# A change to a kernel

A Trainium2 kernel in raw Bass. Each change is traced through the code before it is run; then its result is given, and at the end why.

## The inputs

The reference program's inputs, by name, type and shape:

~~~text
x: float32 [128, 128, 128]
adj: float32 [128, 128, 128]
nodemask: float32 [128, 128]
L0_gnn_W1: float32 [5, 128, 256]
L0_gnn_b1: float32 [5, 256]
L0_gnn_W2: float32 [5, 256, 128]
L0_gnn_b2: float32 [5, 128]
L0_gnn_fusion_w: float32 [5]
L0_ffn_Wg: float32 [8, 128]
L0_ffn_bg: float32 [8]
L0_ffn_W1: float32 [8, 512, 128]
L0_ffn_b1: float32 [8, 512]
L0_ffn_W2: float32 [8, 128, 512]
L0_ffn_b2: float32 [8, 128]
L1_gnn_W: float32 [128, 128]
L1_gnn_b: float32 [128]
L1_ffn_sW1: float32 [128, 128]
L1_ffn_sb1: float32 [128]
L1_ffn_sW2: float32 [128, 128]
L1_ffn_sb2: float32 [128]
L1_ffn_sW3: float32 [128, 128]
L1_ffn_sb3: float32 [128]
L1_ffn_eW1: float32 [4, 128, 128]
L1_ffn_eb1: float32 [4, 128]
L1_ffn_eW2: float32 [4, 128, 64]
L1_ffn_eb2: float32 [4, 64]
L1_ffn_eW3: float32 [4, 64, 128]
L1_ffn_eb3: float32 [4, 128]
L1_ffn_gW: float32 [128, 4]
L1_ffn_gb: float32 [4]
~~~

## The kernel

This version passes the check below. Parts that the changes do not touch are left out, as marked.

~~~python
import numpy as np
import concourse.bass as bass
from concourse import mybir
from contextlib import ExitStack
F32 = mybir.dt.float32
F16 = mybir.dt.float16
F32R = mybir.dt.float32r
I32 = mybir.dt.int32
ALU = mybir.AluOpType
ACT = mybir.ActivationFunctionType
AX = mybir.AxisListType
P = 128
B = 128
N = P
D = P
R = 4
W = R * P
GROUPS = [list(range(25)), [0, 1, 2, 3, 4, 5, 6, 7, 8], [0, 9, 10, 11, 12, 13, 14], [6, 7, 8, 12, 13, 14],
          [3, 4, 5, 9, 10, 11]]
GN = [len(g) for g in GROUPS]
GPT = [P // n for n in GN]
GB = [-(-(-(-B // k)) // R) for k in GPT]
GOFF = [sum(GN[:g]) for g in range(len(GROUPS))]
GR = sum(GN)
NGB = sum(GB)
GHID = 256
E0 = 8
H0 = 512
HC = H0 // P
# ... lines 30 to 36 left out
GWID = GHID + 2 * D + 2 + D
BIG = -3.0e38
def consts():
    i = np.arange(P)
    ident = np.eye(P, dtype=np.float32)
# ... lines 42 to 45 left out
    before = (i[:, None] < i[None, :]).astype(np.float32)
# ... lines 47 to 51 left out
        np.broadcast_to(np.arange(P, dtype=np.float32), (P, P)),
# ... lines 53 to 57 left out
        np.broadcast_to(np.arange(P, dtype=np.float32), (P, P)),
# ... lines 59 to 69 left out
def build(nc, x_tok, x_grp, a_grp, w_grp, fus, wg, bg, w_exp, a_t, w_gcn, b_gcn, mask_t,
          w_s, b_s, e_w1, e_w2, e_w3, b_e, b_out, gw, gb, cf_d, ch_d, sel_d, selp_d, out):
    xln_d = nc.dram_tensor("xln_scratch", (B * N, D), F32, kind="Internal").ap()
    y_d = nc.dram_tensor("expert_rows_scratch", (NTP * TILE, D), F32, kind="Internal").ap()
    c_d = [nc.dram_tensor(f"group_rows_scratch{g}", (GB[g] * R * GPT[g] * GN[g], D), F32, kind="Internal").ap()
           for g in range(len(GROUPS))]
    top = ExitStack()
    with top:
        def alloc(ctx, name, shape, dt=F32):
            return ctx.enter_context(nc.sbuf_tensor(name, shape, dt))
        def bank(ctx, name, shape, dt=F32):
            return ctx.enter_context(nc.psum_tensor(name, shape, dt))
        def sem(name):
            return top.enter_context(nc.semaphore(name))
        def pair(name):
            return [sem(name + "_even"), sem(name + "_odd")]
        def turns(eng, n, body):
            body(0, 0, True, False)
            body(0, 1, True, True)
            with eng.Fori(2, n - 1, 2) as i:
                body(i, 0, True, True)
                body(i, 1, True, True)
            body(n, 0, False, True)
        def turns3(eng, n, body):
            body(0, 0, True, False, False)
            body(0, 1, True, True, False)
            with eng.Fori(2, n - 1, 2) as i:
                body(i, 0, True, True, True)
                body(i, 1, True, True, True)
            body(n, 0, False, True, True)
            body(n, 1, False, False, True)
# ... lines 101 to 104 left out
        ident = cf[:, CF_ID:CF_ID + P]
        pos_i = alloc(top, "pos_i", [P, 2, B], I32)
        prob = alloc(top, "prob", [P, 2, B])
        ids = alloc(top, "ids", [P, NCOL], I32)
        texp = alloc(top, "texp", [P, NTP], I32)
        x_loaded = sem("x_loaded")
        half_set = sem("half_set")
# ... lines 112 to 118 stand in the diff
            fe = alloc(ctx, "fe", [P, 5])
            fm = alloc(ctx, "fm", [P, 4])
            wb = alloc(ctx, "wb", [P, NGB])
            st = [alloc(ctx, f"st{p}", [P, R, 6]) for p in range(2)]
            mv = [alloc(ctx, f"mv{p}", [P, R, 2]) for p in range(2)]
            pre = [alloc(ctx, f"pre{p}", [P, 2 * R]) for p in range(2)]
            root = [alloc(ctx, f"root{p}", [P, 2 * R]) for p in range(2)]
            nz = [alloc(ctx, f"nz{p}", [P, R]) for p in range(2)]
            dinv = [alloc(ctx, f"dinv{p}", [P, R]) for p in range(2)]
# ... lines 128 to 137 stand in the diff
            p_deg = bank(ctx, "p_deg", [P, 512])
            p_y = bank(ctx, "p_y", [P, R, D])
            p_t = bank(ctx, "p_t", [P, R, D])
            p_h = [bank(ctx, f"p_h{c}", [P, W]) for c in range(2)]
            p_z = bank(ctx, "p_z", [P, R, D])
            p_o = bank(ctx, "p_o", [P, R, D])
            c_loaded = sem("g_consts_loaded")
            loaded = pair("g_loaded")
# ... lines 146 to 152 stand in the diff
            pre_s = sem("g_pre_s")
            pre_ready = sem("g_pre_ready")
            root_done = sem("g_root_done")
            dinv_s = sem("g_dinv_s")
            xs_ready = sem("g_xs_ready")
            y_done = sem("g_y_done")
            ys_ready = sem("g_ys_ready")
            t_done = sem("g_t_done")
            yt_ready = sem("g_yt_ready")
            h_done = sem("g_h_done")
            ht_ready = sem("g_ht_ready")
# ... lines 164 to 170 stand in the diff
            batch_of = [(g, b) for g in range(len(GROUPS)) for b in range(GB[g])]
            with nc.Block() as block:
                @block.sync
                def _(sp):
                    sp.dma_start(cf[:, :], cf_d).then_inc(c_loaded, 16)
                    sp.dma_start(ch[:, :], ch_d).then_inc(c_loaded, 16)
# ... lines 177 to 204 stand in the diff
                @block.gpsimd
# ... lines 206 to 286 stand in the diff
                    dve.wait_ge(c_loaded, 48)
                    nc.vector.reduce_max(fm[:, 0:1], fw[:, :], AX.X).then_inc(fus_s, 1)
                    dve.wait_ge(fus_s, 1)
                    nc.vector.tensor_scalar(fe[:, :], fw[:, :], fm[:, 0:1], None, ALU.subtract).then_inc(fus_s, 1)
# ... lines 291 to 295 left out
                    nc.vector.tensor_scalar(fw[:, :], fe[:, :], fm[:, 2:3], None, ALU.mult).then_inc(fus_s, 1)
                    dve.wait_ge(fus_s, 5)
                    for g in range(len(GROUPS)):
                        a = sum(GB[:g])
# ... lines 300 to 316 stand in the diff
                                last = nc.vector.bn_aggr(mv[p][:, k, :], st[p][:, k, :])
# ... lines 318 to 367 stand in the diff
            ct = [alloc(ctx, f"ct{p}", [GR, R, D]) for p in range(2)]
            sel = alloc(ctx, "sel", [GR, P])
            wgt = alloc(ctx, "wgt", [P, E0])
            st = [alloc(ctx, f"gst{p}", [P, R, 6]) for p in range(2)]
# ... lines 372 to 375 left out
            xt = [alloc(ctx, f"gxt{p}", [P, W]) for p in range(2)]
            p_sel = [bank(ctx, f"p_sel{p}", [P, R, D]) for p in range(2)]
            p_t = bank(ctx, "p_gt", [P, R, D])
            NB = B // R
            c_loaded = sem("r_consts_loaded")
            loaded = pair("r_loaded")
# ... lines 382 to 385 left out
            pre_ready = sem("r_pre_ready")
            root_done = sem("r_root_done")
            xl_ready = sem("r_xl_ready")
            t_done = sem("r_t_done")
            xt_ready = sem("r_xt_ready")
            stored = pair("r_stored")
            with nc.Block() as block:
                @block.sync
                def _(sp):
                    sp.dma_start(sel[:, :], sel_d).then_inc(c_loaded, 16)
                    sp.dma_start(wgt[:, :], wg).then_inc(c_loaded, 16)
                    def load(j, p):
                        for g in range(len(GROUPS)):
                            src = c_d[g][0:B * GN[g], :].rearrange("(b n) d -> n b d", n=GN[g])
                            sp.dma_start(ct[p][GOFF[g]:GOFF[g] + GN[g], :, :], src[:, bass.ds(R * j, R), :])\
                              .then_inc(loaded[p], 16)
                    def store(j, p):
                        sp.wait_ge(xl_ready, j + 1)
                        sp.dma_start(xln_d.rearrange("(b n) d -> n b d", n=N)[:, bass.ds(R * j, R), :],
                                     xl[p][:, :, :]).then_inc(stored[p], 16)
                    load(0, 0)
                    load(1, 1)
                    with sp.Fori(0, NB - 3, 2) as i:
                        for p in range(2):
                            sp.wait_ge(sel_done, i + p + 1)
                            load(i + p + 2, p)
# ... lines 412 to 414 left out
                    for p in range(2):
                        sp.wait_ge(stored[p], 8 * NB + 1)
                @block.gpsimd
                def _(pool):
                    with pool.Fori(0, NB - 1, 2) as i:
                        for p in range(2):
                            pool.wait_ge(pre_ready, i + p + 1)
# ... lines 422 to 424 left out
                def _(act):
                    def body(i, p, front, back):
                        j = i + p
                        if back:
                            act.wait_ge(t_done, j)
                            nc.scalar.activation(xt[1 - p][:, :], p_t[:, :, :].rearrange("p r d -> p (r d)"), ACT.Copy)\
                              .then_inc(xt_ready, 1)
                    turns(act, NB, body)
                @block.tensor
                def _(pe):
                    def body(i, p, front, back):
                        j = i + p
                        q = 1 - p
                        if front:
                            pe.wait_ge(loaded[p], 40 * i + 80)
                            if not (isinstance(j, int) and j < 2):
                                pe.wait_ge(x1_ready, j - 1)
                            nc.tensor.matmul(p_sel[p][:, :, :].rearrange("p r d -> p (r d)"), sel[:, :],
                                             ct[p][:, :, :].rearrange("p r d -> p (r d)"),
                                             start=True, stop=True).then_inc(sel_done, 1)
                        if back:
                            pe.wait_ge(xl_ready, j)
                            for k in range(R):
                                last = nc.tensor.transpose(p_t[:, k, :], xl[q][:, k, :], ident)
                            last.then_inc(t_done, 1)
                            pe.wait_ge(xt_ready, j)
                            for k in range(R):
                                nc.tensor.matmul(p_lg[:, bass.ds((j - 1) * (R * E0) + k * E0, E0)],
                                                 xt[q][:, k * P:(k + 1) * P], wgt[:, :],
                                                 start=True, stop=True)
                    pe.wait_ge(c_loaded, 32)
                    turns(pe, NB, body)
                @block.vector
                def _(dve):
                    dve.sem_inc(stored[0], 1)
                    dve.sem_inc(stored[1], 1)
                    def body(i, p, front, back):
                        j = i + p
                        q = 1 - p
                        if front:
                            rows = xtok[:, bass.ds(R * j, R), :]
                            dve.wait_ge(sel_done, j + 1)
                            nc.vector.tensor_tensor(rows, rows, p_sel[p][:, :, :], ALU.add).then_inc(x1_ready, 1)
                        if back:
                            dve.wait_ge(root_done, j)
                            dve.wait_ge(stored[q], 8 * i + 1 if p else 8 * i - 15)
                            for k in range(R):
                                last = nc.vector.tensor_scalar(xl[q][:, k, :], xtok[:, bass.ds(R * (j - 1) + k, 1), :],
                                                               mv[q][:, k, 0:1], root[q][:, k:k + 1],
                                                               ALU.subtract, ALU.mult)
                            last.then_inc(xl_ready, 1)
                        if front:
                            dve.wait_ge(x1_ready, j + 1)
                            dve.sem_inc(passed, 1)
                            for k in range(R):
                                last = nc.vector.bn_stats(st[p][:, k, :], xtok[:, bass.ds(R * j + k, 1), :])
                            last.then_inc(stat_s, 1)
                            dve.wait_ge(stat_s, j + 1)
                            dve.sem_inc(passed, 1)
                            for k in range(R):
                                last = nc.vector.bn_aggr(mv[p][:, k, :], st[p][:, k, :])
                            last.then_inc(mv_s, 1)
                            dve.wait_ge(mv_s, j + 1)
                            nc.vector.tensor_scalar(pre[p][:, :], mv[p][:, :, 1], 1e-5, None, ALU.add)\
                              .then_inc(pre_ready, 1)
                    turns(dve, NB, body)
        with ExitStack() as ctx:
# ... lines 492 to 525 left out
            c_loaded = sem("s_consts_loaded")
# ... lines 527 to 539 left out
            with nc.Block() as block:
                @block.sync
                def _(sp):
                    sp.dma_start(bgs[:, :], bg).then_inc(c_loaded, 16)
# ... lines 544 to 582 left out
                def _(dve):
# ... lines 584 to 590 left out
                    dve.wait_ge(c_loaded, 16)
# ... lines 592 to 677 left out
        with ExitStack() as ctx:
# ... lines 679 to 682 left out
            ht = [alloc(ctx, f"eht{p}", [P, HC, W]) for p in range(2)]
            yt = [alloc(ctx, f"eyt{p}", [P, W]) for p in range(2)]
# ... lines 685 to 687 left out
            p_h = [bank(ctx, f"p_eh{c}", [P, W]) for c in range(HC)]
            p_y = [bank(ctx, f"p_ey{p}", [P, W]) for p in range(2)]
# ... lines 690 to 693 left out
            w_loaded = sem("e_w_loaded")
# ... lines 695 to 700 left out
            ht_ready = sem("e_ht_ready")
            y_done = sem("e_y_done")
            yt_ready = sem("e_yt_ready")
            yo_done = sem("e_yo_done")
            yo_ready = sem("e_yo_ready")
            stored = pair("e_stored")
            with nc.Block() as block:
                @block.sync
                def _(sp):
                    sp.dma_start(wall[:, :, :], w_exp).then_inc(w_loaded, 16)
                    dst = y_d.rearrange("(t p) d -> p t d", p=P)
# ... lines 712 to 754 left out
                def _(pe):
# ... lines 756 to 760 left out
                    def up(j, p, c):
                        nc.tensor.matmul(p_h[c][:, :], w1(p, c), xt[p][:, :], start=True, stop=True).then_inc(h_done, 1)
                    def down(j, p, c):
                        pe.wait_ge(ht_ready, HC * j + c + 1)
                        last = nc.tensor.matmul(p_y[p][:, :], w2(p, c), ht[p][:, c, :], start=(c == 0),
                                                stop=(c == HC - 1))
                        if c == HC - 1:
                            last.then_inc(y_done, 1)
                    def transpose_y(j, p):
                        pe.wait_ge(yt_ready, j + 1)
# ... lines 771 to 805 left out
                def _(dve):
                    dve.sem_inc(stored[0], 1)
                    dve.sem_inc(stored[1], 1)
# ... lines 809 to 812 left out
                    def rows(i, p):
                        j = i + p
                        dve.wait_ge(y_done, j + 1)
                        nc.vector.tensor_scalar(yt[p][:, :], p_y[p][:, :], wc[p][:, CB1 + HC:CB1 + HC + 1], None,
                                                ALU.add).then_inc(yt_ready, 1)
                    def turned(i, p):
                        j = i + p
                        dve.wait_ge(yo_done, j + 1)
                        dve.wait_ge(stored[p], 8 * i + 1)
                        nc.vector.tensor_copy(yo[p][:, :, :], p_yo[:, :, :]).then_inc(yo_ready, 1)
                    dve.wait_ge(w_loaded, 16)
                    take(0, 0)
                    take(1, 1)
                    with dve.Fori(0, NTP - 3, 2) as i:
                        for p in range(2):
                            rows(i, p)
                            dve.wait_ge(yt_ready, i + p + 1)
# ... lines 830 to 834 left out
        with ExitStack() as ctx:
# ... lines 836 to 844 left out
            be = alloc(ctx, "be", [P, E1 + 2])
# ... lines 846 to 868 left out
            he = [alloc(ctx, f"he{e}", [P, W]) for e in range(E1)]
# ... lines 870 to 877 left out
            p_h = [bank(ctx, f"p_lh{k}", [P, W]) for k in range(2)]
            p_t = bank(ctx, "p_lt", [P, R, D])
# ... lines 880 to 886 left out
            c_loaded = sem("l_consts_loaded")
# ... lines 888 to 893 left out
            a_ready = sem("l_a_ready")
            x2_ready = sem("l_x2_ready")
            deg_done = sem("l_deg_done")
            pre_ready = [sem(f"l_pre_ready{k}") for k in range(2)]
# ... lines 898 to 905 left out
            t_done = sem("l_t_done")
# ... lines 907 to 924 left out
            stored = pair("l_stored")
            SX = 17
            NC = 13
            with nc.Block() as block:
                @block.sync
                def _(sp):
                    def load(j, p):
                        sp.dma_start(at[p][:, :, :], a_t[:, bass.ds(R * j, R), :]).then_inc(a_loaded[p], 16)
                    def store(j, p):
                        sp.wait_ge(out_ready, j + 2)
                        sp.dma_start(out.rearrange("b n d -> n b d")[:, bass.ds(R * j, R), :], outx[p][:, :, :])\
                          .then_inc(stored[p], 16)
                    load(0, 0)
                    load(1, 1)
                    for dst, src in ((wgcn[:, :], w_gcn), (bgcn[:, :], b_gcn), (maskt[:, :], mask_t),
# ... lines 940 to 942 left out
                        sp.dma_start(dst, src).then_inc(c_loaded, 16)
# ... lines 944 to 954 left out
                    for p in range(2):
                        sp.wait_ge(stored[p], 8 * NB + 1)
                @block.gpsimd
                def _(pool):
                    def gather(j, p):
                        nc.gpsimd.tensor_copy(idx[p][:, :, :], pos_i[:, :, bass.ds(R * j, R)]).then_inc(idx_ready, 1)
                        pool.wait_ge(idx_ready, j + 1)
                        pool.sem_inc(passed, 1)
# ... lines 963 to 968 left out
                    def plus_one(j, p, n):
                        pool.wait_ge(a_loaded[p], n)
                        nc.gpsimd.tensor_tensor(at[p][:, :, :], at[p][:, :, :],
                                                ident.unsqueeze(1).to_broadcast([P, R, P]), ALU.add)\
                          .then_inc(a_ready, 1)
                    def roots(n, k):
                        pool.wait_ge(pre_ready[k], n)
# ... lines 976 to 985 left out
                    with pool.Fori(1, NB - 4, 2) as i:
# ... lines 987 to 1004 left out
                def _(act):
                    act.sem_inc(stored[0], 1)
                    act.sem_inc(stored[1], 1)
                    act.wait_ge(c_loaded, 16 * NC)
                    act.wait_ge(set_, 2)
                    def relu(c, u, dst, bias):
                        act.wait_ge(h_done, 8 * c + u + 1)
                        nc.scalar.activation(dst, p_h[u % 2][:, :], ACT.Relu, bias=bias).then_inc(h_ready, 1)
                    def normalise(j, k, scale):
                        act.wait_ge(nb_ready[k], j + 1)
                        act.sem_inc(passed, 1)
                        for r in range(R):
                            last = nc.scalar.activation(
                                xn[k][:, r, :], xtok[:, bass.ds(R * j + r, 1), :].rearrange("p a d -> p (a d)"),
                                ACT.Identity, scale=scale[:, r:r + 1], bias=nb[k][:, r:r + 1])
                        last.then_inc(xn_ready[k], 1)
                    def body(i, p, first, middle, back):
                        j = i + p
                        if middle:
                            act.wait_ge(t_done, 2 * j - 1)
                            nc.scalar.activation(x3t[:, :], flat(p_t), ACT.Copy).then_inc(x3t_ready, 1)
                        if back:
                            relu(j - 2, 0, he[0][:, :], be[:, 0:1])
# ... lines 1028 to 1040 stand in the diff
                            relu(j - 2, 4, hs[0][:, :], bs[:, 0:1])
                            relu(j - 2, 5, rp[0][:, :], be[:, E1:E1 + 1])
                            relu(j - 2, 6, rp[1][:, :], be[:, E1 + 1:E1 + 2])
                            relu(j - 2, 7, hs[1][:, :], bs[:, 1:2])
                            act.wait_ge(ct_done, j - 1)
                            nc.scalar.activation(cwt[0:3 * R * E1, :], p_sm[0:3 * R * E1, CT:CT + P], ACT.Copy)\
                              .then_inc(cwt_ready, 1)
                        if middle:
                            normalise(j - 1, 1, root[1])
                            act.wait_ge(t_done, 2 * j)
                            nc.scalar.activation(x4t[:, :], flat(p_t), ACT.Copy).then_inc(x4t_ready, 1)
                        if first:
                            normalise(j, 0, rd)
                    turns3(act, NB, body)
                @block.tensor
                def _(pe):
                    def product(c, u, mms):
                        pe.wait_ge(h_ready, 8 * c + u + 1)
                        for dst, lhs, rhs in mms:
                            last = nc.tensor.matmul(dst, lhs, rhs, start=True, stop=True)
                        last.then_inc(h_done, 1)
                    def spread(dst, pair_):
                        for k in range(R):
                            last = nc.tensor.matmul(dst[:, k, :], selp[:, k, pair_, :], cwt[0:2 * R * E1, :],
                                                    start=True, stop=True)
                        last.then_inc(cb_done, 1)
                    def up(c, e):
                        product(c, e, [(p_h[e % 2][:, :], w1[:, e, :], x4t[:, :])])
                    def second(c, u, pair_):
                        a = 2 * pair_
                        product(c, u, [(p_h[u % 2][0:64, :], w2[:, a, :], he[a][:, :]),
                                       (p_h[u % 2][64:128, :], w2[:, a + 1, :], he[a + 1][:, :])])
                    def body(i, p, first, middle, back):
# ... lines 1074 to 1076 left out
                        if middle:
                            pe.wait_ge(xn_ready[0], j)
                            for k in range(R):
                                last = nc.tensor.transpose(p_t[:, k, :], xn[0][:, k, :], ident)
                            last.then_inc(t_done, 1)
                        if back:
                            up(c, 0)
                        if middle:
# ... lines 1085 to 1089 left out
                        if first:
                            if back:
                                pe.wait_ge(sx, SX * c + 1)
                            pe.wait_ge(a_ready, j + 1)
                            for k in range(R):
                                last = nc.tensor.matmul(p_sm[:, k:k + 1], at[p][:, k, :], ones[:, :],
                                                        start=True, stop=True)
# ... lines 1097 to 1103 stand in the diff
                                last = nc.tensor.matmul(p_ag[:, k, :], at[q][:, k, :], gg[:, k, :],
# ... lines 1105 to 1110 stand in the diff
                            second(c, 5, 0)
                            second(c, 6, 1)
                            product(c, 7, [(p_h[1][:, :], ws[:, P:2 * P], hs[0][:, :])])
                            pe.wait_ge(cw_ready, j - 1)
                            nc.tensor.transpose(p_sm[:, CT:CT + P],
                                                cws[:, :, :, :].rearrange("p c r e -> p (c r e)").bitcast(F32),
                                                ident).then_inc(ct_done, 1)
# ... lines 1118 to 1126 left out
                        if middle:
                            pe.wait_ge(xn_ready[1], j)
                            for k in range(R):
                                last = nc.tensor.transpose(p_t[:, k, :], xn[1][:, k, :], ident)
                            last.then_inc(t_done, 1)
# ... lines 1132 to 1138 left out
                        if middle:
# ... lines 1140 to 1145 left out
                    pe.wait_ge(c_loaded, 16 * NC)
                    turns3(pe, NB, body)
                @block.vector
                def _(dve):
                    dve.sem_inc(h_ready, 2)
                    dve.sem_inc(out_ready, 1)
# ... lines 1152 to 1158 left out
                    dve.wait_ge(c_loaded, 16 * NC)
# ... lines 1160 to 1175 left out
                    def body(i, p, first, middle, back):
# ... lines 1177 to 1262 left out
                        if first:
                            dve.wait_ge(x2_ready, 2 * j + 2)
                            dve.sem_inc(passed, 1)
# ... lines 1266 to 1275 left out
                        if middle:
                            dve.wait_ge(gr_ready, j)
                            batch = xtok[:, bass.ds(R * b, R), :]
                            nc.vector.tensor_tensor(batch, batch, gr[:, :, :], ALU.add).then_inc(x3_ready, 1)
# ... lines 1280 to 1284 left out
                        if middle:
                            dve.wait_ge(x3_ready, j)
                            dve.sem_inc(passed, 1)
# ... lines 1288 to 1307 left out
                        if middle:
                            dve.wait_ge(ln[1], 2 * j - 1)
                            dve.sem_inc(passed, 1)
# ... lines 1311 to 1318 left out
                        if middle:
                            dve.wait_ge(ln[1], 2 * j)
                            nc.vector.tensor_scalar(pre[1][:, 0:R], mv[1][:, :, 1], 1e-5, None, ALU.add)\
                              .then_inc(pre_ready[1], 1)
# ... lines 1323 to 1337 left out
                        if first:
                            dve.wait_ge(ln[0], 2 * j + 1)
                            dve.sem_inc(passed, 1)
# ... lines 1341 to 1347 left out
                        if first:
                            dve.wait_ge(ln[0], 2 * j + 2)
                            nc.vector.tensor_scalar(pre[0][:, 0:R], mv[0][:, :, 1], 1e-5, None, ALU.add)\
                              .then_inc(pre_ready[0], 1)
                        if middle:
                            dve.wait_ge(root_done[1], j)
                            nc.vector.scalar_tensor_tensor(nb[1][:, :], mv[1][:, :, 0], -1.0, root[1][:, 0:R],
                                                           ALU.mult, ALU.mult).then_inc(nb_ready[1], 1)
# ... lines 1356 to 1365 left out
                        if first:
# ... lines 1367 to 1372 left out
                            nc.vector.scalar_tensor_tensor(nb[0][:, :], mv[0][:, :, 0], -1.0, rd[:, :],
                                                           ALU.mult, ALU.mult).then_inc(nb_ready[0], 1)
# ... lines 1375 to 1380 left out
def layout(x, adj, nodemask, L0_gnn_W1, L0_gnn_b1, L0_gnn_W2, L0_gnn_b2, L0_gnn_fusion_w, L0_ffn_Wg, L0_ffn_bg,
# ... lines 1382 to 1387 left out
    a_grp = np.zeros((NGB, P, R, P), f)
    w_grp = np.zeros((NGB, P, GWID), f)
    j = 0
    for g, nodes in enumerate(GROUPS):
        n, per = GN[g], GPT[g]
        for b in range(GB[g]):
            for k in range(R):
                first = (b * R + k) * per
# ... lines 1396 to 1408 left out
        np.zeros((P, E0, 1), f)], axis=2)
# ... lines 1410 to 1439 left out
~~~

## The check

Each version is built for the chip and then run in the instruction-level simulator with its race detector on. The run must end, and the outputs must be finite and agree with the reference within bounds. A version can fail by a data race, a semaphore race, a deadlock, NaN or inf, wrong values, a read of memory that it has not written, or a refusal by the build. The simulator fills memory that was never written with NaN and refuses most reads of bytes that still belong to an earlier tile.

## Change 1, to the kernel above

~~~diff
--- before.py
+++ after.py
@@ -112,7 +112,9 @@
         passed = sem("passed")
         with ExitStack() as ctx:
             xg = [alloc(ctx, f"xg{p}", [P, R, D]) for p in range(2)]
+            ar = [alloc(ctx, f"ar{p}", [P, R, P]) for p in range(2)]
             ag = [alloc(ctx, f"ag{p}", [P, R, P]) for p in range(2)]
+            ah = [alloc(ctx, f"ah{p}", [P, R, P]) for p in range(2)]
             wj = [alloc(ctx, f"wj{p}", [P, GWID]) for p in range(2)]
             ones = alloc(ctx, "ones", [P, 1])
             fw = alloc(ctx, "fw", [P, 5])
@@ -128,10 +130,10 @@
             dsc = [alloc(ctx, f"dsc{p}", [P, R]) for p in range(2)]
             wdi = [alloc(ctx, f"wdi{p}", [P, R]) for p in range(2)]
             xs = [alloc(ctx, f"xs{p}", [P, R, D]) for p in range(2)]
-            ys = [alloc(ctx, f"ys{p}", [P, R, D]) for p in range(2)]
-            yt = [alloc(ctx, f"yt{p}", [P, W]) for p in range(2)]
-            ht = [alloc(ctx, f"ht{p}", [P, 2, W]) for p in range(2)]
-            zs = [alloc(ctx, f"zs{p}", [P, R, D]) for p in range(2)]
+            ys = alloc(ctx, "ys", [P, R, D])
+            yt = alloc(ctx, "yt", [P, W])
+            ht = alloc(ctx, "ht", [P, 2, W])
+            zs = alloc(ctx, "zs", [P, R, D])
             b2w = [alloc(ctx, f"b2w{p}", [P, D]) for p in range(2)]
             os_ = [alloc(ctx, f"os{p}", [P, R, D]) for p in range(2)]
             orl = [alloc(ctx, f"orl{p}", [P, R, D]) for p in range(2)]
@@ -146,7 +148,10 @@
             set_ = sem("g_set")
             fus_exp = sem("g_fus_exp")
             fus_s = sem("g_fus_steps")
-            a_ready = sem("g_a_ready")
+            w_loaded = pair("g_w_loaded")
+            ag_ready = sem("g_ag_ready")
+            ah_ready = sem("g_ah_ready")
+            b2_s = sem("g_b2_s")
             deg_done = sem("g_deg_done")
             stat_s = sem("g_stat_s")
             mv_s = sem("g_mv_s")
@@ -164,7 +169,6 @@
             z_done = sem("g_z_done")
             zs_ready = sem("g_zs_ready")
             o_done = sem("g_o_done")
-            os_s = sem("g_os_s")
             os_ready = sem("g_os_ready")
             orl_ready = sem("g_orl_ready")
             stored = pair("g_stored")
@@ -177,28 +181,29 @@
                     sp.dma_start(fw[:, :], fus).then_inc(c_loaded, 16)
                     def load(j):
                         sp.dma_start(xg[j % 2][:, :, :], x_grp[j]).then_inc(loaded[j % 2], 16)
-                        sp.dma_start(ag[j % 2][:, :, :], a_grp[j]).then_inc(loaded[j % 2], 16)
-                        sp.dma_start(wj[j % 2][:, :], w_grp[j]).then_inc(loaded[j % 2], 16)
+                        sp.dma_start(ar[j % 2][:, :, :], a_grp[j]).then_inc(loaded[j % 2], 16)
+                    def store(j):
+                        g, b = batch_of[j]
+                        rows = GPT[g] * GN[g]
+                        dst = c_d[g][b * R * rows:(b + 1) * R * rows, :].rearrange("(k r) d -> r k d", r=rows)
+                        sp.wait_ge(orl_ready, j + 1)
+                        sp.dma_start(dst, orl[j % 2][0:rows, :, :]).then_inc(stored[j % 2], 16)
                     load(0)
                     load(1)
-                    for j, (g, b) in enumerate(batch_of):
-                        if j % 2 == 0:
+                    for j in range(NGB + 3):
+                        if j >= 3:
+                            store(j - 3)
+                        if j < NGB:
+                            if j >= 2:
+                                sp.wait_ge(z_done, j - 1)
+                            sp.dma_start(wj[j % 2][:, :], w_grp[j]).then_inc(w_loaded[j % 2], 16)
+                        if j % 2 == 0 and j < NGB:
                             n = B * j // NGB, B * (j + 2) // NGB
                             sp.dma_start(xtok[:, n[0]:n[1], :], x_tok[:, n[0]:n[1], :]).then_inc(x_loaded, 16)
-                        if j >= 1:
-                            sp.wait_ge(orl_ready, j)
-                            pg, pb = batch_of[j - 1]
-                            rows = GPT[pg] * GN[pg]
-                            dst = c_d[pg][pb * R * rows:(pb + 1) * R * rows, :].rearrange("(k r) d -> r k d", r=rows)
-                            sp.dma_start(dst, orl[(j - 1) % 2][0:rows, :, :]).then_inc(stored[(j - 1) % 2], 16)
-                            if j + 1 < NGB:
-                                sp.wait_ge(o_done, j)
-                                load(j + 1)
-                    sp.wait_ge(orl_ready, NGB)
-                    pg, pb = batch_of[-1]
-                    rows = GPT[pg] * GN[pg]
-                    dst = c_d[pg][pb * R * rows:(pb + 1) * R * rows, :].rearrange("(k r) d -> r k d", r=rows)
-                    sp.dma_start(dst, orl[(NGB - 1) % 2][0:rows, :, :]).then_inc(stored[(NGB - 1) % 2], 16)
+                        if j + 2 < NGB:
+                            sp.wait_ge(xs_ready, j + 1)
+                            sp.wait_ge(ah_ready, j + 1)
+                            load(j + 2)
                     sp.wait_ge(stored[0], 16 * (NGB // 2) + 1)
                     sp.wait_ge(stored[1], 16 * (NGB // 2) + 1)
                     sp.wait_ge(x_loaded, 16 * (NGB // 2))
@@ -206,81 +211,93 @@
                 def _(pool):
                     nc.gpsimd.memset(mhalf[:, :], -0.5).then_inc(half_set, 1)
                     pool.wait_ge(half_set, 1)
-                    with pool.Fori(0, NGB - 1, 2) as i:
-                        for p in range(2):
-                            pool.wait_ge(pre_ready, i + p + 1)
+                    pool.wait_ge(c_loaded, 48)
+                    plus = ident.unsqueeze(1).to_broadcast([P, R, P])
+                    def body(i, p, first, middle, back):
+                        j = i + p
+                        if first:
+                            pool.wait_ge(loaded[p], 16 * i + 32)
+                            if middle:
+                                pool.wait_ge(y_done, j)
+                            nc.gpsimd.tensor_tensor(ag[p][:, :, :], ar[p][:, :, :], plus, ALU.add)\
+                              .then_inc(ag_ready, 1)
+                            pool.wait_ge(pre_ready, j + 1)
                             nc.gpsimd.tensor_tensor(root[p][:, :], pre[p][:, :], mhalf[:, :], ALU.pow)\
                               .then_inc(root_done, 1)
+                            if back:
+                                pool.wait_ge(o_done, j - 1)
+                            nc.gpsimd.tensor_tensor(ah[p][:, :, :], ar[p][:, :, :], plus, ALU.add)\
+                              .then_inc(ah_ready, 1)
+                    turns3(pool, NGB, body)
                 @block.scalar
                 def _(act):
                     act.sem_inc(stored[0], 1)
                     act.sem_inc(stored[1], 1)
                     act.wait_ge(fus_s, 2)
                     nc.scalar.activation(fe[:, :], fe[:, :], ACT.Exp).then_inc(fus_exp, 1)
-                    def body(i, p, front, back):
+                    def body(i, p, first, middle, back):
                         j = i + p
                         q = 1 - p
-                        if back:
+                        if middle:
+                            act.wait_ge(t_done, j)
+                            nc.scalar.activation(yt[:, :], p_t[:, :, :].rearrange("p r d -> p (r d)"), ACT.Copy)\
+                              .then_inc(yt_ready, 1)
                             for c in range(2):
                                 act.wait_ge(h_done, 2 * j + c - 1)
-                                nc.scalar.activation(ht[q][:, c, :], p_h[c][:, :], ACT.Relu,
+                                nc.scalar.activation(ht[:, c, :], p_h[c][:, :], ACT.Relu,
                                                      bias=wj[q][:, GHID + 2 * D + c:GHID + 2 * D + c + 1])\
                                   .then_inc(ht_ready, 1)
-                        if front:
-                            act.wait_ge(t_done, j + 1)
-                            nc.scalar.activation(yt[p][:, :], p_t[:, :, :].rearrange("p r d -> p (r d)"), ACT.Copy)\
-                              .then_inc(yt_ready, 1)
                         if back:
                             act.wait_ge(os_ready, j)
-                            act.wait_ge(stored[q], 8 * i + 1 if p else 8 * i - 15)
-                            nc.scalar.activation(orl[q][:, :, :], os_[q][:, :, :], ACT.Relu).then_inc(orl_ready, 1)
-                    turns(act, NGB, body)
+                            act.wait_ge(stored[p], 8 * i - 15)
+                            nc.scalar.activation(orl[p][:, :, :], os_[p][:, :, :], ACT.Relu).then_inc(orl_ready, 1)
+                    turns3(act, NGB, body)
                 @block.tensor
                 def _(pe):
-                    def body(i, p, front, back):
+                    def body(i, p, first, middle, back):
                         j = i + p
                         q = 1 - p
-                        if front:
-                            pe.wait_ge(a_ready, j + 1)
+                        if middle:
+                            pe.wait_ge(xs_ready, j)
+                            for k in range(R):
+                                last = nc.tensor.matmul(p_y[:, k, :], ag[q][:, k, :], xs[q][:, k, :],
+                                                        start=True, stop=True)
+                            last.then_inc(y_done, 1)
+                        if back:
+                            pe.wait_ge(ht_ready, 2 * j - 2)
+                            for k in range(R):
+                                for c in range(2):
+                                    last = nc.tensor.matmul(p_z[:, k, :], ht[:, c, k * P:(k + 1) * P],
+                                                            wj[p][:, GHID + c * D:GHID + (c + 1) * D],
+                                                            start=(c == 0), stop=(c == 1))
+                            last.then_inc(z_done, 1)
+                        if first:
+                            pe.wait_ge(ag_ready, j + 1)
                             for k in range(R):
                                 last = nc.tensor.matmul(p_deg[:, k:k + 1], ag[p][:, k, :], ones[:, :],
                                                         start=True, stop=True)
                             last.then_inc(deg_done, 1)
-                        if back:
+                        if middle:
+                            pe.wait_ge(ys_ready, j)
+                            for k in range(R):
+                                last = nc.tensor.transpose(p_t[:, k, :], ys[:, k, :], ident)
+                            last.then_inc(t_done, 1)
+                        if back:
+                            pe.wait_ge(zs_ready, j - 1)
+                            pe.wait_ge(os_ready, j - 1)
+                            for k in range(R):
+                                last = nc.tensor.matmul(p_o[:, k, :], ah[p][:, k, :], zs[:, k, :],
+                                                        start=True, stop=True)
+                            last.then_inc(o_done, 1)
+                        if middle:
+                            pe.wait_ge(w_loaded[q], 8 * i + 16 if p else 8 * i)
                             pe.wait_ge(yt_ready, j)
                             for c in range(2):
-                                nc.tensor.matmul(p_h[c][:, :], wj[q][:, c * P:(c + 1) * P], yt[q][:, :],
+                                nc.tensor.matmul(p_h[c][:, :], wj[q][:, c * P:(c + 1) * P], yt[:, :],
                                                  start=True, stop=True).then_inc(h_done, 1)
-                        if front:
-                            pe.wait_ge(xs_ready, j + 1)
-                            for k in range(R):
-                                last = nc.tensor.matmul(p_y[:, k, :], ag[p][:, k, :], xs[p][:, k, :],
-                                                        start=True, stop=True)
-                            last.then_inc(y_done, 1)
-                        if back:
-                            pe.wait_ge(ht_ready, 2 * j)
-                            for k in range(R):
-                                for c in range(2):
-                                    last = nc.tensor.matmul(p_z[:, k, :], ht[q][:, c, k * P:(k + 1) * P],
-                                                            wj[q][:, GHID + c * D:GHID + (c + 1) * D],
-                                                            start=(c == 0), stop=(c == 1))
-                            last.then_inc(z_done, 1)
-                        if front:
-                            pe.wait_ge(ys_ready, j + 1)
-                            for k in range(R):
-                                last = nc.tensor.transpose(p_t[:, k, :], ys[p][:, k, :], ident)
-                            last.then_inc(t_done, 1)
-                        if back:
-                            pe.wait_ge(zs_ready, j)
-                            if not (isinstance(j, int) and j < 2):
-                                pe.wait_ge(os_s, j - 1)
-                            for k in range(R):
-                                last = nc.tensor.matmul(p_o[:, k, :], ag[q][:, k, :], zs[q][:, k, :],
-                                                        start=True, stop=True)
-                            last.then_inc(o_done, 1)
                     pe.wait_ge(set_, 1)
                     pe.wait_ge(c_loaded, 48)
-                    turns(pe, NGB, body)
+                    turns3(pe, NGB, body)
                 @block.vector
                 def _(dve):
                     nc.vector.memset(ones[:, :], 1.0).then_inc(set_, 1)
@@ -300,17 +317,21 @@
                         last = nc.vector.tensor_copy(wb[:, a:a + GB[g]], fw[:, g:g + 1].to_broadcast([P, GB[g]]))
                     last.then_inc(fus_s, 1)
                     dve.wait_ge(fus_s, 6)
-                    def body(i, p, front, back):
+                    dve.sem_inc(os_ready, 1)
+                    def body(i, p, first, middle, back):
                         j = i + p
                         q = 1 - p
-                        if front:
-                            dve.wait_ge(loaded[p], 24 * i + 48)
-                            nc.vector.tensor_tensor(ag[p][:, :, :], ag[p][:, :, :],
-                                                    ident.unsqueeze(1).to_broadcast([P, R, P]), ALU.add)\
-                              .then_inc(a_ready, 1)
+                        if first:
+                            dve.wait_ge(loaded[p], 16 * i + 32)
                             for k in range(R):
                                 last = nc.vector.bn_stats(st[p][:, k, :], xg[p][:, k, :])
                             last.then_inc(stat_s, 1)
+                        if middle:
+                            dve.wait_ge(y_done, j)
+                            nc.vector.tensor_tensor(ys[:, :, :], p_y[:, :, :],
+                                                    dinv[q][:, :].unsqueeze(2).to_broadcast([P, R, D]), ALU.mult)\
+                              .then_inc(ys_ready, 1)
+                        if first:
                             dve.wait_ge(stat_s, j + 1)
                             dve.sem_inc(passed, 1)
                             for k in range(R):
@@ -318,50 +339,50 @@
                             last.then_inc(mv_s, 1)
                             dve.wait_ge(mv_s, j + 1)
                             nc.vector.tensor_scalar(pre[p][:, 0:R], mv[p][:, :, 1], 1e-5, None, ALU.add)
+                        if back:
+                            dve.wait_ge(z_done, j - 1)
+                            nc.vector.tensor_tensor(zs[:, :, :], p_z[:, :, :],
+                                                    dinv[p][:, :].unsqueeze(2).to_broadcast([P, R, D]), ALU.mult)\
+                              .then_inc(zs_ready, 1)
+                        if first:
                             dve.wait_ge(deg_done, j + 1)
                             nc.vector.tensor_scalar(nz[p][:, :], p_deg[:, 0:R], 0.0, None, ALU.is_equal)\
                               .then_inc(pre_s, 1)
                             dve.wait_ge(pre_s, j + 1)
                             nc.vector.tensor_tensor(pre[p][:, R:2 * R], p_deg[:, 0:R], nz[p][:, :], ALU.add)\
                               .then_inc(pre_ready, 1)
-                        if front:
                             nc.vector.tensor_scalar(nz[p][:, :], nz[p][:, :], -1.0, 1.0, ALU.mult, ALU.add)\
                               .then_inc(dinv_s, 1)
-                            dve.wait_ge(dinv_s, 4 * j + 1)
+                        if middle:
+                            dve.wait_ge(w_loaded[q], 8 * i + 16 if p else 8 * i)
+                            if back:
+                                dve.wait_ge(os_ready, j - 1)
+                            nc.vector.tensor_scalar(wdi[q][:, :], dinv[q][:, :], wb[:, bass.ds(j - 1, 1)], None,
+                                                    ALU.mult)
+                            nc.vector.tensor_scalar(b2w[q][:, :], wj[q][:, GWID - D:GWID], wb[:, bass.ds(j - 1, 1)],
+                                                    None, ALU.mult).then_inc(b2_s, 1)
+                        if first:
+                            dve.wait_ge(dinv_s, 3 * j + 1)
                             dve.wait_ge(root_done, j + 1)
                             nc.vector.tensor_tensor(dinv[p][:, :], nz[p][:, :], root[p][:, R:2 * R], ALU.mult)\
                               .then_inc(dinv_s, 1)
-                            dve.wait_ge(dinv_s, 4 * j + 2)
+                            dve.wait_ge(dinv_s, 3 * j + 2)
                             nc.vector.tensor_tensor(dsc[p][:, :], dinv[p][:, :], root[p][:, 0:R], ALU.mult)\
                               .then_inc(dinv_s, 1)
-                            nc.vector.tensor_scalar(wdi[p][:, :], dinv[p][:, :], wb[:, bass.ds(j, 1)], None, ALU.mult)
-                            nc.vector.tensor_scalar(b2w[p][:, :], wj[p][:, GWID - D:GWID], wb[:, bass.ds(j, 1)],
-                                                    None, ALU.mult).then_inc(dinv_s, 1)
-                            dve.wait_ge(dinv_s, 4 * j + 4)
+                            dve.wait_ge(dinv_s, 3 * j + 3)
                             for k in range(R):
                                 last = nc.vector.tensor_scalar(xs[p][:, k, :], xg[p][:, k, :], mv[p][:, k, 0:1],
                                                                dsc[p][:, k:k + 1], ALU.subtract, ALU.mult)
                             last.then_inc(xs_ready, 1)
                         if back:
-                            dve.wait_ge(z_done, j)
-                            nc.vector.tensor_tensor(zs[q][:, :, :], p_z[:, :, :],
-                                                    dinv[q][:, :].unsqueeze(2).to_broadcast([P, R, D]), ALU.mult)\
-                              .then_inc(zs_ready, 1)
-                        if front:
-                            dve.wait_ge(y_done, j + 1)
-                            nc.vector.tensor_tensor(ys[p][:, :, :], p_y[:, :, :],
-                                                    dinv[p][:, :].unsqueeze(2).to_broadcast([P, R, D]), ALU.mult)\
-                              .then_inc(ys_ready, 1)
-                        if back:
-                            dve.wait_ge(o_done, j)
-                            nc.vector.tensor_tensor(os_[q][:, :, :], p_o[:, :, :],
-                                                    wdi[q][:, :].unsqueeze(2).to_broadcast([P, R, D]), ALU.mult)\
-                              .then_inc(os_s, 1)
-                            dve.wait_ge(os_s, j)
-                            nc.vector.tensor_tensor(os_[q][:, :, :], os_[q][:, :, :],
-                                                    b2w[q][:, :].unsqueeze(1).to_broadcast([P, R, D]), ALU.add)\
-                              .then_inc(os_ready, 1)
-                    turns(dve, NGB, body)
+                            dve.wait_ge(o_done, j - 1)
+                            dve.wait_ge(b2_s, j - 1)
+                            for k in range(R):
+                                last = nc.vector.scalar_tensor_tensor(os_[p][:, k, :], p_o[:, k, :],
+                                                                      wdi[p][:, k:k + 1], b2w[p][:, :],
+                                                                      ALU.mult, ALU.add)
+                            last.then_inc(os_ready, 1)
+                    turns3(dve, NGB, body)
         lgp = top.enter_context(ExitStack())
         p_lg = bank(lgp, "p_lg", [P, B * E0])
         with ExitStack() as ctx:
@@ -1028,13 +1049,13 @@
                             act.wait_ge(d_ready, 2 * j - 3)
                             nc.scalar.activation(sm[1][:, :, :], sm[1][:, :, :], ACT.Exp).then_inc(exp_done, 1)
                             relu(j - 2, 1, he[1][:, :], be[:, 1:2])
-                            relu(j - 2, 2, he[2][:, :], be[:, 2:3])
                         if middle:
                             act.wait_ge(ag_done, j)
                             for k in range(R):
                                 last = nc.scalar.activation(gr[:, k, :], p_ag[:, k, :], ACT.Relu, scale=dm[:, k:k + 1])
                             last.then_inc(gr_ready, 1)
                         if back:
+                            relu(j - 2, 2, he[2][:, :], be[:, 2:3])
                             relu(j - 2, 3, he[3][:, :], be[:, 3:4])
                             act.wait_ge(d_ready, 2 * j - 2)
                             nc.scalar.activation(sv[4][:, :], sv[4][:, :], ACT.Exp).then_inc(exp_done, 1)
@@ -1097,7 +1118,6 @@
                             last.then_inc(deg_done, 1)
                         if back:
                             up(c, 1)
-                            up(c, 2)
                         if middle:
                             pe.wait_ge(gg_ready, j)
                             for k in range(R):
@@ -1105,6 +1125,7 @@
                                                         start=True, stop=True)
                             last.then_inc(ag_done, 1)
                         if back:
+                            up(c, 2)
                             up(c, 3)
                             product(c, 4, [(p_h[0][:, :], ws[:, 0:P], x4t[:, :])])
                         if back:
~~~

### Trace

1. Hunks in order.
- Allocations: adds `ar[2]` (raw adjacency) and `ah[2]` (a second copy plus identity). `ys`, `yt`, `ht`, `zs` become single buffers.
- Semaphores: `a_ready` and `os_s` go. `w_loaded` (pair), `ag_ready`, `ah_ready`, `b2_s` come.
- SP: `load` fills `xg` and `ar`. `wj` has its own DMA and semaphore. Stores lag three batches.
- Pool: builds `ag`, `root`, `ah`, under `turns3`.
- ACT, PE, DVE: three stages, with batch j in `first`, j-1 in `middle`, j-2 in `back`. The two `os_` operations fuse into `scalar_tensor_tensor`, and `os_ready` is seeded with 1.
- Last section: unit 2 (`up(c, 2)` and `relu(j - 2, 2, ...)`) moves behind the `ag`/`gr` work.

2. Sizes. `GPT` = [5,14,18,21,21] and `GB` = [7,3,2,2,2], so `NGB` = 16. The bodies are (0,0), (0,1), i=2..14, (16,0) with middle+back, and (16,1) with back only. SBUF gains 4 × 2 KiB and loses 2+2+4+2 KiB per partition, so it shrinks.

3. Loads. Each `load` adds 32 to `loaded[p]`. `wait_ge(loaded[p], 16 * i + 32)` asks for 32 at i=0, 64 at i=2 and 256 at i=14, the full count each time. `load(j + 2)` overwrites `xg` and `ar` after `xs_ready` j+1 and `ah_ready` j+1. The `ag` add read `ar` earlier on Pool, and its completion also reached Pool through deg and `pre_ready`. These reads are closed.

4. `wj`. For batch j-1, `8 * i + 16 if p else 8 * i` gives 16 at j=1, 16 at j=2 (odd buffer) and 128 at (16,0), all correct. Could the reload for j overtake DVE's `b2w` read of batch j-2? The reload waits `z_done` j-1. That z follows `pe.wait_ge(xs_ready, j)` in PE body j, and DVE issues `b2w` of batch j-2 before the `xs` of batch j-1. Each DVE operation starts only after the earlier pipe empties, as the Trainium skill's VectorE page describes, so that read is done. The ACT bias read precedes `ht_ready`, which z awaits.

5. Deadlock by hand, body j=2. Pool waits `y_done` 2, which PE gives first from `xs_ready` 2. PE's z of batch 0 waits `ht_ready` 2, which ACT gives in body 1. `ag_ready` 3 then feeds deg, and `pre_ready` 3 follows after `zs` of batch 0. Pool's `ah` waits `o_done` 1, and PE's o needs `zs_ready` 1 and `os_ready` 1 (the seed). SP at j=2 waits `z_done` 1, then `xs_ready` 3 and `ah_ready` 3. No cycle appears. The final store counts are 16·8+1 = 129, matching the waits.

6. Single buffers. `zs` is rewritten in DVE body j after `o_done` j-2 was awaited in body j-1. `ys` is rewritten after `y_done` j, which PE issues after the older transposes; matmuls complete in program order. `yt` waits `t_done` j, later on PE than the `p_h` products of batch j-2. `ht` waits h of batch j-1, issued behind z of batch j-2. All four hold.

7. PSUM. `p_y`: PE waited `ys_ready` j-1 before body j. `p_t`: `yt_ready` j-1. `p_h`: `ht_ready` 2j-2 precedes the new h. `p_z`: `zs_ready` j-2 came in the previous body. `p_o`: `os_ready` j-1 counts the seed plus batches through j-3. `p_deg`: `xs_ready` j follows DVE's reads. No bank is met by two engines.

8. DVE state. `dinv_s` now gains three per body (nz, dinv, dsc), and the waits 3j+1, 3j+2, 3j+3 fit. `wdi`/`b2w` of parity q are overwritten after `os_ready` j-1; `b2_s` j-1 covers their use. `os_[p]` is rewritten after `o_done`. That o follows z, which needs `ht` from ACT body j-1, later than the `orl` read in ACT body j-2. `stored[p]` asks 1 at i=2, 17 at i=4 and 113 at i=16, correct. The fused operation takes one PSUM tensor, an SBUF scalar and an SBUF tensor, which is legal.

9. `ag`. Writes wait `y_done` j, beyond the last read of batch j-2. PE's deg waits `ag_ready` j+1, and y of that batch comes later on PE.

10. `ah`. Pool's write of batch j waits `o_done` j-1, so the overwrite is safe. What tells PE that the new contents exist? PE's `back` waits only `zs_ready` j-1 and `os_ready` j-1 before `ah[p][:, k, :]`. The only wait on `ah_ready` is SP's, under `if j + 2 < NGB`, so its last value is 14.

11. Could another wait stand in? In PE body j, deg waits `ag_ready` j+1 ahead of o. For j=2, `ag_ready` 3 comes from Pool body 2, after the `ah` of batch 0 on Pool. Each Q7 core handles its own 16 partitions and takes instructions in turn, and an instruction completes only when all eight cores finish, per the skill's GPSIMD page, so batch j-2 is covered. For (16,0), batch 14: PE awaited `ag_ready` 16 in body 15, issued after the `ah` of batch 14. Covered too.

12. Body (16,1), batch 15, reads `ah[1]`. Pool wrote it in body 15 as its very last instruction, after `root_done` 16 and a wait for `o_done` 14. Nothing later on Pool increments anything. PE's waits after that are `xs_ready` 16, `ys_ready` 16, `yt_ready` 16, `ht_ready` 30 and 32, `zs_ready` 15 and 16, `os_ready` 15 and 16, and `w_loaded[1]` 128. On the Pool side these reach back at most to `root_done` 16, which precedes the `ah` add. SP's `wj` of batch 15 depends on `z_done` 14 and at most `ah_ready` 14. No path runs from `ah_ready` 16 to PE. The read of `ah[1]` and the Pool write are unordered.

13. Last section. PE runs up0, up1, ag, up2, up3; ACT runs relu0, relu1, gr, relu2, relu3. `up(c, 2)` waits `h_ready` 8c+3, met by the two seeds and relu0; `relu` 2 waits `h_done` 8c+3. Both engines moved alike, so the counts fit. DVE's part is left out.

14. Weighing. Counts, banks, single buffers and space hold, and no cycle is visible. The one fault found is the missing order between Pool's `ah` add for batch 15 and PE's final `p_o` matmuls. In time the add would probably finish well before, so the values would likely be right, but no semaphore orders it on any schedule. A race detector that follows ordering should report it: a data race on `ah1`.

Verdict before the run: it fails with a data race (chance of passing: 10 in 100).

### Result

The version failed with a data race.

~~~text
RaceCondition: Single-core race (core 0)
READ(ah1) without proper synchronization with prior op WRITE(ah1) which is Pool instruction #54, but this READ is only synchronized with Pool instructions through #53.
Prior Instruction I-232 :  PL TensorTensor wait:S[g_o_done]>=R[Pool_Pool_turns3_fori_204_i_snap_207] out=[dt.float32@ah1_set:[[512, 128], [1, 512]]] in=[dt.float32@ar1_set:[[512, 128], [1, 512]], dt.float32@cf_set:[[401, 128], [0, 4], [1, 128]]] op=AluOpType.add  update:S[g_ah_ready]++1
Current Instruction I-459 :  PE Matmult wait:S[g_os_ready]>=16 out=[dt.float32@p_o_set:[[512, 128], [1, 128]]] in=[dt.float32@zs_set:[[512, 128], [1, 128]], dt.float32@ah1_set:[[512, 128], [1, 128]]] start_tensor_calc=True stop_tensor_calc=True tile_size=(128, 128) tile_position=(0, 0) 
~~~

## Trying a fix

Step 12 found this fault. READ(ah1) is PE's I-459; WRITE(ah1) is Pool #54, whose order reaches PE only through #53. PE needs `ah_ready` j-1 before its `p_o` matmuls, which also covers the case that step 11 closes through other waits.

~~~diff
--- before.py
+++ after.py
@@ -285,4 +285,5 @@
                         if back:
                             pe.wait_ge(zs_ready, j - 1)
+                            pe.wait_ge(ah_ready, j - 1)
                             pe.wait_ge(os_ready, j - 1)
                             for k in range(R):
~~~

Pool raises `ah_ready` once per batch, so j-1 covers batch j-2: 1 in body 2 and 16 in body (16, 1). Pool's add for batch j-2 waits only for `o_done` j-3, already given by PE's previous bodies, so no cycle is added. No space changes. The remaining risk is a later fault that the first report hid, chiefly in the last section, where the DVE part of the unit 2 move is left out. Chance of passing: 86 in 100.

The patched version passed the check.

The run confirms the missing wait as the fault reported; the patched version was not run on a chip. The patch cures it, giving up nothing of the change; for batches 0 to 14 the wait repeats the `ag_ready` cover. "waits only for `o_done` j-3" is too narrow: that add also stands behind Pool's waits on `loaded`, `y_done` and `pre_ready`, all met earlier. The hunk in the last section was not tested alone.

## Why change 1 failed

The Trainium skill's architecture page gives the deciding rule: the engines run in parallel and synchronize only through semaphores. Before the change PE's `p_o` matmuls read `ag`, whose in-place add was awaited through `a_ready` j+1 before deg. The split left the second copy without that wait. On a chip a late add would let PE read an unfinished `ah1`; that it comes late there is not run.

The trace in hindsight. Steps 10 to 12 decided it: the missing PE wait, the cover from `ag_ready` for batches 0 to 14, and the last body without it.

Step 4 is false in "Each DVE operation starts only after the earlier pipe empties": the VectorE page says a next operation that is not held starts earlier. Its conclusion about `wj` is not contradicted; the patched version has those lines unchanged and passes in the simulator.

Step 14's view that the add probably finishes well before is a guess, not run. Step 13 left DVE's part open because those lines are left out; the patched version, with the same lines there, passes. No second fault was reported.

To carry over. When a change splits one buffer into two that another engine fills at different times, check that every write of each copy is ordered before its reader, by a wait on that copy's own semaphore or by another wait that covers it. Trace the last batch as well, where the later instruction that gives such cover may not exist.
